# Sharing one-hot construction between two engines, and a new interleaving of gather turns, pair and weight splits, and first-layer matmuls

A Trainium2 kernel in raw Bass, reviewed for correctness before it was run.

## The reference

~~~python
import numpy as np
import jax
import jax.numpy as jnp
def _softmax(x, axis=-1):
    return jax.nn.softmax(x, axis=axis)
def _gelu(x):
    return jax.nn.gelu(x, approximate=True)
def _silu(x):
    return jax.nn.silu(x)
def _sigmoid(x):
    return jax.nn.sigmoid(x)
def _layernorm(x, axis=-1, eps=1e-05):
    m = jnp.mean(x, axis=axis, keepdims=True)
    v = jnp.var(x, axis=axis, keepdims=True)
    return (x - m) / jnp.sqrt(v + eps)
def _scatter_add(tgt, idx, src, axis=0):
    return tgt.at[idx].add(src)
def _segment_sum(src, seg, n):
    return jax.ops.segment_sum(src, seg, n)
kernel_name = 'mk_dlrm_tower_d1_rec_r8_f4e223'
def setup_inputs(seed: int=0):
    np.random.seed(seed)
    _w = jnp.asarray
    def _rec_inputs():
        import jax
        import jax.numpy as jnp
        _tk = jax.random.key(seed)
        ids = jnp.stack([jax.random.randint(jax.random.fold_in(_tk, 200 + f), (512,), 0, v, jnp.int32) for f, v in enumerate([1000, 1250, 1000, 125000, 1000, 12500, 1000, 1000, 1000, 1000, 1250, 1000, 1000, 1250, 1000, 12500, 12500, 1250, 12500, 1000, 1250, 1250, 1250, 1250, 1000, 12500])], axis=1)
        tbl_0 = 0.05 * jax.random.normal(jax.random.fold_in(_tk, 500 + 0), (1000, 128), jnp.float32)
        tbl_1 = 0.05 * jax.random.normal(jax.random.fold_in(_tk, 500 + 1), (1250, 128), jnp.float32)
        tbl_2 = 0.05 * jax.random.normal(jax.random.fold_in(_tk, 500 + 2), (1000, 128), jnp.float32)
        tbl_3 = 0.05 * jax.random.normal(jax.random.fold_in(_tk, 500 + 3), (125000, 128), jnp.float32)
        tbl_4 = 0.05 * jax.random.normal(jax.random.fold_in(_tk, 500 + 4), (1000, 128), jnp.float32)
        tbl_5 = 0.05 * jax.random.normal(jax.random.fold_in(_tk, 500 + 5), (12500, 128), jnp.float32)
        tbl_6 = 0.05 * jax.random.normal(jax.random.fold_in(_tk, 500 + 6), (1000, 128), jnp.float32)
        tbl_7 = 0.05 * jax.random.normal(jax.random.fold_in(_tk, 500 + 7), (1000, 128), jnp.float32)
        tbl_8 = 0.05 * jax.random.normal(jax.random.fold_in(_tk, 500 + 8), (1000, 128), jnp.float32)
        tbl_9 = 0.05 * jax.random.normal(jax.random.fold_in(_tk, 500 + 9), (1000, 128), jnp.float32)
        tbl_10 = 0.05 * jax.random.normal(jax.random.fold_in(_tk, 500 + 10), (1250, 128), jnp.float32)
        tbl_11 = 0.05 * jax.random.normal(jax.random.fold_in(_tk, 500 + 11), (1000, 128), jnp.float32)
        tbl_12 = 0.05 * jax.random.normal(jax.random.fold_in(_tk, 500 + 12), (1000, 128), jnp.float32)
        tbl_13 = 0.05 * jax.random.normal(jax.random.fold_in(_tk, 500 + 13), (1250, 128), jnp.float32)
        tbl_14 = 0.05 * jax.random.normal(jax.random.fold_in(_tk, 500 + 14), (1000, 128), jnp.float32)
        tbl_15 = 0.05 * jax.random.normal(jax.random.fold_in(_tk, 500 + 15), (12500, 128), jnp.float32)
        tbl_16 = 0.05 * jax.random.normal(jax.random.fold_in(_tk, 500 + 16), (12500, 128), jnp.float32)
        tbl_17 = 0.05 * jax.random.normal(jax.random.fold_in(_tk, 500 + 17), (1250, 128), jnp.float32)
        tbl_18 = 0.05 * jax.random.normal(jax.random.fold_in(_tk, 500 + 18), (12500, 128), jnp.float32)
        tbl_19 = 0.05 * jax.random.normal(jax.random.fold_in(_tk, 500 + 19), (1000, 128), jnp.float32)
        tbl_20 = 0.05 * jax.random.normal(jax.random.fold_in(_tk, 500 + 20), (1250, 128), jnp.float32)
        tbl_21 = 0.05 * jax.random.normal(jax.random.fold_in(_tk, 500 + 21), (1250, 128), jnp.float32)
        tbl_22 = 0.05 * jax.random.normal(jax.random.fold_in(_tk, 500 + 22), (1250, 128), jnp.float32)
        tbl_23 = 0.05 * jax.random.normal(jax.random.fold_in(_tk, 500 + 23), (1250, 128), jnp.float32)
        tbl_24 = 0.05 * jax.random.normal(jax.random.fold_in(_tk, 500 + 24), (1000, 128), jnp.float32)
        tbl_25 = 0.05 * jax.random.normal(jax.random.fold_in(_tk, 500 + 25), (12500, 128), jnp.float32)
        _rk = jax.random.fold_in(_tk, 7)
        r_dense_features = -0.000520686 + 1.00062 * jax.random.normal(jax.random.fold_in(_rk, 101), (512, 128), jnp.float32)
        W_top1 = 0.0405887 * jax.random.normal(jax.random.fold_in(_tk, 801), (607, 512), jnp.float32)
        W_top2 = 0.0441942 * jax.random.normal(jax.random.fold_in(_tk, 802), (512, 256), jnp.float32)
        W_top3 = 0.0625 * jax.random.normal(jax.random.fold_in(_tk, 803), (256, 1), jnp.float32)
        b_top1 = jnp.zeros((512,), jnp.float32)
        b_top2 = jnp.zeros((256,), jnp.float32)
        return (r_dense_features, ids, tbl_0, tbl_1, tbl_2, tbl_3, tbl_4, tbl_5, tbl_6, tbl_7, tbl_8, tbl_9, tbl_10, tbl_11, tbl_12, tbl_13, tbl_14, tbl_15, tbl_16, tbl_17, tbl_18, tbl_19, tbl_20, tbl_21, tbl_22, tbl_23, tbl_24, tbl_25, W_top1, b_top1, W_top2, b_top2, W_top3)
    r_dense_features, ids, tbl_0, tbl_1, tbl_2, tbl_3, tbl_4, tbl_5, tbl_6, tbl_7, tbl_8, tbl_9, tbl_10, tbl_11, tbl_12, tbl_13, tbl_14, tbl_15, tbl_16, tbl_17, tbl_18, tbl_19, tbl_20, tbl_21, tbl_22, tbl_23, tbl_24, tbl_25, W_top1, b_top1, W_top2, b_top2, W_top3 = _rec_inputs()
    def _L0_rec_setup():
        import jax, jax.numpy as jnp
        import numpy as np
        F = 26
        N = F + 1
        _TRIU_I, _TRIU_J = np.triu_indices(N, k=1)
        key = jax.random.key(seed)
        k1, k2 = jax.random.split(key)
        B, D = (2048, 128)
        dense_features = jax.random.normal(k1, (B, D), dtype=jnp.float32)
        sparse_features = jax.random.normal(k2, (B, F, D), dtype=jnp.float32)
        return {'dense_features': dense_features, 'sparse_features': sparse_features}
    _L0_rec_all = _L0_rec_setup()
    _L0_rec_in = {k: v for k, v in _L0_rec_all.items() if k in ()}
    del _L0_rec_all
    return {'r_dense_features': r_dense_features, 'ids': ids, 'tbl_0': tbl_0, 'tbl_1': tbl_1, 'tbl_2': tbl_2, 'tbl_3': tbl_3, 'tbl_4': tbl_4, 'tbl_5': tbl_5, 'tbl_6': tbl_6, 'tbl_7': tbl_7, 'tbl_8': tbl_8, 'tbl_9': tbl_9, 'tbl_10': tbl_10, 'tbl_11': tbl_11, 'tbl_12': tbl_12, 'tbl_13': tbl_13, 'tbl_14': tbl_14, 'tbl_15': tbl_15, 'tbl_16': tbl_16, 'tbl_17': tbl_17, 'tbl_18': tbl_18, 'tbl_19': tbl_19, 'tbl_20': tbl_20, 'tbl_21': tbl_21, 'tbl_22': tbl_22, 'tbl_23': tbl_23, 'tbl_24': tbl_24, 'tbl_25': tbl_25, 'W_top1': W_top1, 'b_top1': b_top1, 'W_top2': W_top2, 'b_top2': b_top2, 'W_top3': W_top3}
def reference(r_dense_features, ids, tbl_0, tbl_1, tbl_2, tbl_3, tbl_4, tbl_5, tbl_6, tbl_7, tbl_8, tbl_9, tbl_10, tbl_11, tbl_12, tbl_13, tbl_14, tbl_15, tbl_16, tbl_17, tbl_18, tbl_19, tbl_20, tbl_21, tbl_22, tbl_23, tbl_24, tbl_25, W_top1, b_top1, W_top2, b_top2, W_top3):
    import jax
    import jax.numpy as jnp
    def _L0_rec_ref(dense_features, sparse_features):
        import jax, jax.numpy as jnp
        import numpy as np
        F = 26
        N = F + 1
        _TRIU_I, _TRIU_J = np.triu_indices(N, k=1)
        combined = jnp.concatenate([dense_features[:, None, :], sparse_features], axis=1)
        interactions = jnp.einsum('bnd,bmd->bnm', combined, combined)
        interactions_flat = interactions[:, _TRIU_I, _TRIU_J]
        return jnp.concatenate([dense_features, interactions_flat], axis=1)
    e = jnp.stack([tbl_0[ids[:, 0]], tbl_1[ids[:, 1]], tbl_2[ids[:, 2]], tbl_3[ids[:, 3]], tbl_4[ids[:, 4]], tbl_5[ids[:, 5]], tbl_6[ids[:, 6]], tbl_7[ids[:, 7]], tbl_8[ids[:, 8]], tbl_9[ids[:, 9]], tbl_10[ids[:, 10]], tbl_11[ids[:, 11]], tbl_12[ids[:, 12]], tbl_13[ids[:, 13]], tbl_14[ids[:, 14]], tbl_15[ids[:, 15]], tbl_16[ids[:, 16]], tbl_17[ids[:, 17]], tbl_18[ids[:, 18]], tbl_19[ids[:, 19]], tbl_20[ids[:, 20]], tbl_21[ids[:, 21]], tbl_22[ids[:, 22]], tbl_23[ids[:, 23]], tbl_24[ids[:, 24]], tbl_25[ids[:, 25]]], axis=1)
    z = _L0_rec_ref(r_dense_features, e)
    z = z.reshape(z.shape[0], -1)
    h = jnp.concatenate([z, r_dense_features], axis=1)
    h = jnp.maximum(h @ W_top1 + b_top1, 0.0)
    h = jnp.maximum(h @ W_top2 + b_top2, 0.0)
    y = h @ W_top3
    return y
_drawn_inputs = setup_inputs
def setup_inputs(seed=0):
    import zlib
    import numpy as np
    out = dict(_drawn_inputs(seed))
    spreads = {'b_top1': (0.0, 0.1), 'b_top2': (0.0, 0.1)}
    factors = {}
    for name, (base, spread) in spreads.items():
        noise = np.random.default_rng([zlib.crc32(name.encode()), seed]).standard_normal(out[name].shape)
        drawn = base * np.exp(spread * noise) if base else spread * noise
        out[name] = jnp.asarray(drawn.astype(out[name].dtype))
    for name, factor in factors.items():
        out[name] = (out[name] * factor).astype(out[name].dtype)
    return out
~~~

## The kernel before

This version passed the check below.

~~~python
from contextlib import ExitStack
import concourse.bass as bass
from concourse import mybir
F32 = mybir.dt.float32
F32R = mybir.dt.float32r
F16 = mybir.dt.float16
I32 = mybir.dt.int32
U32 = mybir.dt.uint32
ALU = mybir.AluOpType
ACT = mybir.ActivationFunctionType
P = 128
QUAD = 32
ONE_HOT = (0, 2, 4, 6, 7, 8, 9)
def runs(fields):
    out, i = [], 0
    while i < len(fields):
        step = fields[i + 1] - fields[i] if i + 1 < len(fields) else 1
        n = 1
        while i + n < len(fields) and fields[i + n] - fields[i + n - 1] == step:
            n += 1
        out.append((i, fields[i], step, n))
        i += n
    return out
def dlrm_tower(nc, dense, ids, tables, w_top1, b_top1, w_top2, b_top2, w_top3, out):
    B, D = dense.shape
    F = ids.shape[1]
    N = F + 1
    T = B // P
    H1, H2 = w_top1.shape[1], w_top2.shape[1]
    O1, O2 = H1 // P, H2 // P
    M = N - 1
    CH = -(-M // (P // QUAD))
    NQ = P // QUAD
    assert D == P and B == T * P and N <= QUAD
    gathered = [f for f in range(F) if f not in ONE_HOT]
    groups = [gathered[i:i + 4] for i in range(0, len(gathered), 4)]
    NG = len(groups)
    S = len(ONE_HOT)
    TP = [max(p for p in range(1, P + 1) if tables[f].shape[0] % p == 0) for f in ONE_HOT]
    TC = [tables[f].shape[0] // p for f, p in zip(ONE_HOT, TP)]
    assert max(tables[f].shape[0] for f in ONE_HOT) <= 2048
    TPX, TCX = max(TP), max(TC)
    C1 = CH + 1
    BATCHES = ((0, T - 1), (T - 1, T))
    BW = max(b - a for a, b in BATCHES) * P
    HALF = P // 2
    SPAN = 8
    GANGS = P // (4 * SPAN)
    with ExitStack() as ctx:
        def sb(name, shape, dt):
            return ctx.enter_context(nc.sbuf_tensor(name, shape, dt))
        def ps(name, shape, dt):
            return ctx.enter_context(nc.psum_tensor(name, shape, dt))
        def sem(name):
            return ctx.enter_context(nc.semaphore(name))
        ids_i = sb("ids_i", [P, T, F], I32)
        ids_h = sb("ids_h", [P, T, F], F16)
        ident = sb("ident", [P, P], F32)
        ident_h = sb("ident_h", [P, P], F16)
        row_i = sb("row_i", [P, TCX], I32)
        row_of = {tc: sb(f"row_of{tc}", [P, tc], F32) for tc in sorted(set(TC))}
        row_of_i = {tc: sb(f"row_of_i{tc}", [P, tc], I32) for tc in sorted(set(TC))}
        dense_r = sb("dense_r", [P, T, D], F32)
        dense_t = sb("dense_t", [P, B], F32)
        dense_hi = sb("dense_hi", [P, BW], F32R)
        dense_lo = sb("dense_lo", [P, BW], F32R)
        rows = sb("rows", [P, 2, len(gathered), D], F32)
        table = sb("table", [TPX, 2, TCX, D], F32)
        table_hi = sb("table_hi", [TPX, 2, TCX, D], F32R)
        table_lo = sb("table_lo", [TPX, 2, TCX, D], F32R)
        ids_bc = sb("ids_bc", [P, 2, B], F32)
        one_hot = sb("one_hot", [P, 2, TCX, B], F32R)
        assert B == H1 and TCX == C1 and O2 == 2
        w1_hi, w1_lo = one_hot[:, 0], one_hot[:, 1]
        vecs_t = sb("vecs_t", [P, T, P, QUAD], F32)
        pairs = sb("pairs", [P, CH, P], F32)
        pairs_hi = sb("pairs_hi", [P, CH, BW], F32R)
        pairs_lo = sb("pairs_lo", [P, CH, BW], F32R)
        w1_pair = sb("w1_pair", [P, CH, H1], F32)
        w1_d = sb("w1_d", [P, 2, H1], F32)
        w2 = sb("w2", [P, O1, H2], F32)
        w3 = sb("w3", [P, O2], F32)
        b1 = sb("b1", [P, O1], F32)
        b2 = sb("b2", [P, O2], F32)
        h1 = sb("h1", [P, O1, BW], F32)
        h2 = ids_bc[:, :, 0:BW]
        y = sb("y", [1, P, T], F32)
        turned = [ps(f"turned{i}", [P, 4, P], F32) for i in range(2)]
        gram = [ps(f"gram{i}", [P, SPAN, P], F32) for i in range(2)]
        acc = [ps(f"acc{i}", [P, B], F32) for i in range(2)]
        ids_landed = sem("ids_landed")
        dense_landed = sem("dense_landed")
        table_landed = [sem(f"table_landed{s}") for s in range(S)]
        group_landed = [[sem(f"group_landed{t}_{j}") for j in range(NG)] for t in range(T)]
        w1_landed = sem("w1_landed")
        rest_landed = sem("rest_landed")
        ident_zero = sem("ident_zero")
        ident_ready = sem("ident_ready")
        iota_ready = sem("iota_ready")
        consts_ready = sem("consts_ready")
        pads_ready = sem("pads_ready")
        w1_zero = sem("w1_zero")
        w1_ready = sem("w1_ready")
        acc_ready = sem("acc_ready")
        acc_kept = sem("acc_kept")
        hi_ready = sem("hi_ready")
        lo_ready = sem("lo_ready")
        hot_ready = sem("hot_ready")
        turned_ready = sem("turned_ready")
        kept_act = sem("kept_act")
        kept_dve = sem("kept_dve")
        gram_ready = sem("gram_ready")
        moved_act = sem("moved_act")
        moved_dve = sem("moved_dve")
        pairs_hi_ready = sem("pairs_hi_ready")
        pairs_split = sem("pairs_split")
        w1_hi_ready = sem("w1_hi_ready")
        w1_lo_ready = sem("w1_lo_ready")
        dense_split = sem("dense_split")
        out_written = sem("out_written")
        uses = [("dense", None, None)] + [("hot", s, None) for s in range(S)]
        uses += [("group", t, j) for t in range(T) for j in range(NG)]
        number = {u: n for n, u in enumerate(uses)}
        by_act = [u[0] != "group" or n % 2 == 0 for n, u in enumerate(uses)]
        kept = {}
        for n, u in enumerate(uses):
            same = by_act[:n + 1].count(by_act[n])
            kept[n] = (kept_act if by_act[n] else kept_dve, same)
        acc_uses = [("ids", s, None) for s in range(S)]
        for a in range(len(BATCHES)):
            acc_uses += [("one", a, o) for o in range(O1)] + [("two", a, o) for o in range(O2)] + [("three", a, 0)]
        acc_number = {u: n for n, u in enumerate(acc_uses)}
        layers = [[u for u in acc_uses if u[1] == a and u[0] != "ids"] for a in range(len(BATCHES))]
        steps = [("turn", 0, j) for j in range(NG)]
        for t in range(T - 1):
            for k in range(max(GANGS, NG)):
                if k < GANGS:
                    steps.append(("gram", t, k))
                if t < T - 2 and k < NG:
                    steps.append(("turn", t + 1, k))
        early, late = layers[0][:-1], layers[0][-1:]
        for i, u in enumerate(early):
            steps.append(u)
            if i < NG - 1:
                steps.append(("turn", T - 1, i))
        steps.append(("turn", T - 1, NG - 1))
        steps += [("gram", T - 1, 0)] + late + [("gram", T - 1, k) for k in range(1, GANGS)] + layers[1]
        assert sorted(x for x in steps if x[0] == "turn") == [("turn", t, j) for t in range(T) for j in range(NG)]
        def vec_slots(t, n, step, count):
            v = vecs_t[:, t].rearrange("d b n -> d n b")
            return v[:, n:n + step * (count - 1) + 1:step, :]
        def gram_block(s, q, w, g):
            col = s * M + q * CH
            return gram[g % 2][QUAD * s:QUAD * s + QUAD, :, col:col + w].rearrange("n k c -> n c k")
        def pair_place(s, q, w, g):
            b = g % GANGS * SPAN * 4
            return pairs[QUAD * q:QUAD * q + QUAD, 0:w, b + s:b + 4 * SPAN:4]
        def w1_chunk(c):
            return w1_pair[:, c, :] if c < CH else w1_d[:, 0, :]
        block = ctx.enter_context(nc.Block())
        @block.sync
        def _(sp):
            sp.dma_start(ids_i[:], ids.rearrange("(p t) f -> p t f", t=T)).then_inc(ids_landed, 16)
            def load_table(s):
                src = tables[ONE_HOT[s]].rearrange("(p c) d -> p c d", c=TC[s])
                cut = TP[s] // 16 * 16
                if s >= 2:
                    sp.wait_ge(hi_ready, s - 1)
                    sp.wait_ge(lo_ready, s - 1)
                sp.dma_start(table[0:cut, s % 2, 0:TC[s], :], src[0:cut]).then_inc(table_landed[s], 16)
                sp.dma_start(table[cut:TP[s], s % 2, 0:TC[s], :], src[cut:TP[s]]).then_inc(table_landed[s], 16)
            def load_w1(m):
                q, c = divmod(m, CH)
                first = D + m * N - m * (m + 1) // 2
                sp.dma_start(w1_pair[QUAD * q + m + 1:QUAD * q + N, c, :],
                             w_top1[first:first + N - 1 - m, :]).then_inc(w1_landed, 16)
            load_table(0)
            sp.dma_start(dense_r[:], dense.rearrange("(p t) d -> p t d", t=T)).then_inc(dense_landed, 16)
            for s in range(1, 4):
                load_table(s)
            sp.wait_ge(w1_zero, 1)
            per = -(-M // (S - 4))
            for s in range(4, S):
                for m in range(per * (s - 4), min(M, per * (s - 3))):
                    load_w1(m)
                load_table(s)
            sp.dma_start(w1_d[:, 0, :], w_top1[0:D, :]).then_inc(w1_landed, 16)
            sp.dma_start(w1_d[:, 1, :], w_top1[w_top1.shape[0] - D:, :]).then_inc(w1_landed, 16)
            sp.dma_start(w2[:], w_top2.rearrange("(c p) n -> p c n", p=P)).then_inc(rest_landed, 16)
            with nc.allow_non_contiguous_dma(reason="biases and a column, one element per partition"):
                sp.dma_start(b1[:], b_top1.rearrange("(c p) -> p c", p=P)).then_inc(rest_landed, 16)
                sp.dma_start(b2[:], b_top2.rearrange("(c p) -> p c", p=P)).then_inc(rest_landed, 16)
                sp.dma_start(w3[:], w_top3.rearrange("(c p) o -> p (c o)", p=P)).then_inc(rest_landed, 16)
            sp.wait_ge(acc_kept, len(acc_uses))
            sp.dma_start(out.rearrange("(a b) o -> a (b o)", a=1),
                         y[:].rearrange("a p t -> a (p t)")).then_inc(out_written, 16)
            sp.wait_ge(out_written, 16)
        @block.gpsimd
        def _(pool):
            pool.memset(ident[:], 0.0).then_inc(ident_zero, 1)
            pool.wait_ge(ident_zero, 1)
            pool.affine_select(out=ident[:], in_=ident[:], compare_op=ALU.not_equal, fill=1.0, base=0,
                               pattern=[[-1, P]], channel_multiplier=1).then_inc(ident_ready, 1)
            for tc in sorted(row_of):
                pool.iota(row_of_i[tc][:], pattern=[[1, tc]], base=0, channel_multiplier=tc).then_inc(iota_ready, 1)
            pool.wait_ge(ids_landed, 16)
            at = {f: i for i, f in enumerate(gathered)}
            for t in range(T):
                for j, group in enumerate(groups):
                    if t >= 2:
                        pool.wait_ge(turned_ready, number["group", t - 2, j] + 1)
                    for f in group:
                        pool.indirect_dma_start(
                            rows[:, t % 2, at[f], :], None, tables[f],
                            bass.IndirectOffsetOnAxis(ap=ids_i[:, t, f:f + 1].bitcast(U32), axis=0),
                        ).then_inc(group_landed[t][j], 16)
        @block.vector
        def _(dve):
            dve.wait_ge(iota_ready, len(row_of))
            for tc in sorted(row_of):
                nc.vector.tensor_copy(row_of[tc][:], row_of_i[tc][:])
            dve.wait_ge(ident_ready, 1)
            nc.vector.tensor_copy(ident_h[:], ident[:])
            dve.wait_ge(ids_landed, 16)
            nc.vector.tensor_scalar(ids_h[:], ids_i[:], 2047.0, None, ALU.min).then_inc(consts_ready, 1)
            dve.wait_ge(consts_ready, 1)
            for s in range(S):
                dve.wait_ge(acc_kept, s + 1)
                if s >= 2:
                    dve.wait_ge(turned_ready, number["hot", s - 2, None] + 1)
                for c in range(TC[s]):
                    nc.vector.tensor_scalar(one_hot[0:TP[s], s % 2, c, :], ids_bc[0:TP[s], s % 2, :],
                                            row_of[TC[s]][0:TP[s], c:c + 1], None,
                                            ALU.is_equal).then_inc(hot_ready, 1)
                    if c == 3:
                        dve.wait_ge(hi_ready, s + 1)
                        nc.vector.tensor_tensor(table_lo[0:TP[s], s % 2, 0:TC[s], :],
                                                table[0:TP[s], s % 2, 0:TC[s], :],
                                                table_hi[0:TP[s], s % 2, 0:TC[s], :],
                                                ALU.subtract).then_inc(lo_ready, 1)
            dve.wait_ge(kept_act, 1)
            nc.vector.tensor_copy(dense_hi[:], dense_t[:, 0:BW]).then_inc(dense_split, 1)
            dve.wait_ge(dense_split, 1)
            nc.vector.tensor_tensor(dense_lo[:], dense_t[:, 0:BW], dense_hi[:], ALU.subtract).then_inc(dense_split, 1)
            def split_pairs(t, half):
                src = pairs[:, :, half * HALF:half * HALF + HALF]
                at = t * P + half * HALF
                hi, lo = pairs_hi[:, :, at:at + HALF], pairs_lo[:, :, at:at + HALF]
                dve.wait_ge(moved_act, GANGS * t + 2 * half + 2)
                dve.wait_ge(moved_dve, GANGS * t + 2 * half + 2)
                nc.vector.tensor_copy(hi, src).then_inc(pairs_hi_ready, 1)
                dve.wait_ge(pairs_hi_ready, 2 * t + half + 1)
                nc.vector.tensor_tensor(lo, src, hi, ALU.subtract).then_inc(pairs_split, 1)
            def turned_kept(t, j):
                n = number["group", t, j]
                if not by_act[n]:
                    dve.wait_ge(turned_ready, n + 1)
                    for at, f, step, count in runs(groups[j]):
                        last = nc.vector.tensor_copy(vec_slots(t, f + 1, step, count),
                                                     turned[n % 2][:, at:at + count, :])
                    last.then_inc(kept_dve, 1)
            def pairs_moved(t, k):
                g = GANGS * t + k
                dve.wait_ge(gram_ready, g + 1)
                if k == 0 and t:
                    dve.wait_ge(pairs_split, 2 * t)
                for s in (2, 3):
                    for q in range(NQ):
                        w = min(CH, M - CH * q)
                        last = nc.vector.tensor_copy(pair_place(s, q, w, g), gram_block(s, q, w, g))
                last.then_inc(moved_dve, 1)
                if k % 2 and t < T - 1:
                    split_pairs(t, k // 2)
                if g == 0:
                    dve.wait_ge(w1_landed, 16 * (M + 2))
                    nc.vector.tensor_tensor(w1_d[:, 0, :], w1_d[:, 0, :], w1_d[:, 1, :],
                                            ALU.add).then_inc(w1_ready, 1)
                c = g - 3
                if 0 <= c < C1:
                    dve.wait_ge(w1_hi_ready, c + 1)
                    nc.vector.tensor_tensor(w1_lo[:, c, :], w1_chunk(c), w1_hi[:, c, :],
                                            ALU.subtract).then_inc(w1_lo_ready, 1)
            for kind, a, i in steps:
                if kind == "turn":
                    turned_kept(a, i)
                elif kind == "gram":
                    pairs_moved(a, i)
        @block.scalar
        def _(act):
            def keep(n):
                kind, a, j = uses[n]
                act.wait_ge(turned_ready, n + 1)
                if kind == "dense":
                    for t in range(T):
                        nc.scalar.activation(vec_slots(t, 0, 1, 1), turned[n % 2][:, t:t + 1, :], ACT.Copy)
                    last = nc.scalar.activation(dense_t[:].rearrange("d (t b) -> d t b", t=T), turned[n % 2][:], ACT.Copy)
                elif kind == "hot":
                    v = vecs_t[:, :, :, ONE_HOT[a] + 1]
                    last = nc.scalar.activation(v, turned[n % 2][:], ACT.Copy)
                else:
                    for at, f, step, count in runs(groups[j]):
                        last = nc.scalar.activation(vec_slots(a, f + 1, step, count),
                                                    turned[n % 2][:, at:at + count, :], ACT.Copy)
                last.then_inc(kept_act, 1)
            def spread_kept(s):
                act.wait_ge(acc_ready, s + 1)
                if s >= 2:
                    act.wait_ge(hot_ready, sum(TC[:s - 1]))
                nc.scalar.activation(ids_bc[:, s % 2, :], acc[s % 2][:], ACT.Copy).then_inc(acc_kept, 1)
            def table_high(s):
                act.wait_ge(table_landed[s], 32)
                if s >= 2:
                    act.wait_ge(turned_ready, number["hot", s - 2, None] + 1)
                nc.scalar.activation(table_hi[0:TP[s], s % 2, 0:TC[s], :], table[0:TP[s], s % 2, 0:TC[s], :],
                                     ACT.Copy).then_inc(hi_ready, 1)
            spread_kept(0)
            table_high(0)
            keep(0)
            spread_kept(1)
            table_high(1)
            act.wait_ge(ident_ready, 1)
            for c in range(CH):
                last = nc.scalar.activation(w1_pair[:, c, :].rearrange("p (a b) -> p a b", b=P),
                                            ident[:].rearrange("p (a b) -> p a b", a=1).to_broadcast([P, H1 // P, P]),
                                            ACT.Copy, scale=0.0)
            last.then_inc(w1_zero, 1)
            for s in range(1, S):
                keep(number["hot", s - 1, None])
                if s + 1 < S:
                    spread_kept(s + 1)
                    table_high(s + 1)
                if s == 1:
                    for t in range(T):
                        nc.scalar.activation(vecs_t[:, t, :, N:QUAD], ident[:].rearrange("p (a b) -> p b a", a=1).to_broadcast([P, P, QUAD - N]),
                                             ACT.Copy, scale=0.0)
                    last = nc.scalar.activation(pairs[P - QUAD:P, M - CH * (NQ - 1):CH, :],
                                                ident[P - QUAD:P, :].rearrange("p (a b) -> p a b", a=1).to_broadcast([QUAD, NQ * CH - M, P]),
                                                ACT.Copy, scale=0.0)
                    last.then_inc(pads_ready, 1)
            keep(number["hot", S - 1, None])
            def layer_kept(kind, batch, o):
                n = acc_number[kind, batch, o]
                first, end = BATCHES[batch]
                w = (end - first) * P
                act.wait_ge(acc_ready, n + 1)
                if kind == "one":
                    last = nc.scalar.activation(h1[:, o, 0:w], acc[n % 2][:, 0:w], ACT.Relu, bias=b1[:, o:o + 1])
                elif kind == "two":
                    last = nc.scalar.activation(h2[:, o, 0:w], acc[n % 2][:, 0:w], ACT.Relu, bias=b2[:, o:o + 1])
                else:
                    last = nc.scalar.activation(y[0:1, :, first:end],
                                                acc[n % 2][0:1, 0:w].rearrange("a (t p) -> a p t", p=P), ACT.Copy)
                last.then_inc(acc_kept, 1)
            act.wait_ge(rest_landed, 64)
            def pairs_moved(t, k):
                g = GANGS * t + k
                act.wait_ge(gram_ready, g + 1)
                if k == 0 and t:
                    act.wait_ge(pairs_split, 2 * t)
                for s in (0, 1):
                    for q in range(NQ):
                        w = min(CH, M - CH * q)
                        last = nc.scalar.activation(pair_place(s, q, w, g), gram_block(s, q, w, g), ACT.Copy)
                last.then_inc(moved_act, 1)
                if g == 0:
                    act.wait_ge(turned_ready, number["hot", S - 1, None] + 1)
                    act.wait_ge(w1_landed, 16 * (M + 2))
                if g < C1:
                    if g == CH:
                        act.wait_ge(w1_ready, 1)
                    nc.scalar.activation(w1_hi[:, g, :], w1_chunk(g), ACT.Copy).then_inc(w1_hi_ready, 1)
            for kind, a, i in steps:
                if kind == "turn":
                    if by_act[number["group", a, i]]:
                        keep(number["group", a, i])
                elif kind == "gram":
                    pairs_moved(a, i)
                else:
                    layer_kept(kind, a, i)
        @block.tensor
        def _(pe):
            def bank_free(n):
                if n >= 2:
                    pe.wait_ge(*kept[n - 2])
            def spread_ids(s):
                if s >= 2:
                    pe.wait_ge(acc_kept, s - 1)
                for t in range(T):
                    col = ids_h[:, t, ONE_HOT[s]:ONE_HOT[s] + 1]
                    last = nc.tensor.matmul(acc[s % 2][:, t * P:t * P + P], col.to_broadcast([P, P]), ident_h[:],
                                            start=True, stop=True)
                last.then_inc(acc_ready, 1)
            pe.wait_ge(consts_ready, 1)
            spread_ids(0)
            pe.wait_ge(ident_ready, 1)
            pe.wait_ge(dense_landed, 16)
            for t in range(T):
                last = nc.tensor.transpose(turned[0][:, t, :], dense_r[:, t, :], ident[:])
            last.then_inc(turned_ready, 1)
            def layer(kind, batch, o):
                n = acc_number[kind, batch, o]
                first, end = BATCHES[batch]
                w = (end - first) * P
                oc = slice(o * P, o * P + P)
                pe.wait_ge(acc_kept, n - 1)
                if kind == "one":
                    if batch == 0 and o == 0:
                        pe.wait_ge(pairs_split, 2 * end)
                        pe.wait_ge(w1_lo_ready, C1)
                        pe.wait_ge(dense_split, 2)
                    if batch == 1 and o == 0:
                        pe.wait_ge(moved_act, GANGS * T)
                        pe.wait_ge(moved_dve, GANGS * T)
                    for c in range(C1):
                        if batch == 1:
                            x = pairs[:, c, :] if c < CH else dense_t[:, first * P:end * P]
                            last = nc.tensor.matmul(acc[n % 2][:, 0:w], w1_chunk(c)[:, oc], x,
                                                    start=(c == 0), stop=(c == C1 - 1))
                            continue
                        if c < CH:
                            x_hi, x_lo = pairs_hi[:, c, :], pairs_lo[:, c, :]
                        else:
                            x_hi, x_lo = dense_hi[:], dense_lo[:]
                        nc.tensor.matmul(acc[n % 2][:, 0:w], w1_hi[:, c, oc], x_hi, start=(c == 0), stop=False)
                        nc.tensor.matmul(acc[n % 2][:, 0:w], w1_hi[:, c, oc], x_lo, start=False, stop=False)
                        last = nc.tensor.matmul(acc[n % 2][:, 0:w], w1_lo[:, c, oc], x_hi,
                                                start=False, stop=(c == C1 - 1))
                elif kind == "two":
                    if o == 0:
                        pe.wait_ge(acc_kept, n)
                    for c in range(O1):
                        last = nc.tensor.matmul(acc[n % 2][:, 0:w], w2[:, c, oc], h1[:, c, 0:w],
                                                start=(c == 0), stop=(c == O1 - 1))
                else:
                    pe.wait_ge(acc_kept, n)
                    for c in range(O2):
                        last = nc.tensor.matmul(acc[n % 2][0:1, 0:w], w3[:, c:c + 1], h2[:, c, 0:w],
                                                start=(c == 0), stop=(c == O2 - 1))
                last.then_inc(acc_ready, 1)
            for s in range(S):
                if s + 1 < S:
                    spread_ids(s + 1)
                n = number["hot", s, None]
                bank_free(n)
                for part in (table_hi, table_lo):
                    for c in range(TC[s]):
                        if part is table_hi:
                            pe.wait_ge(hot_ready, sum(TC[:s]) + c + 1)
                        if c == 0:
                            pe.wait_ge(hi_ready if part is table_hi else lo_ready, s + 1)
                        last = nc.tensor.matmul(turned[n % 2][:], part[0:TP[s], s % 2, c, :],
                                                one_hot[0:TP[s], s % 2, c, :],
                                                start=(c == 0 and part is table_hi),
                                                stop=(c == TC[s] - 1 and part is table_lo))
                last.then_inc(turned_ready, 1)
            at = {f: i for i, f in enumerate(gathered)}
            def turn(t, j):
                n = number["group", t, j]
                bank_free(n)
                pe.wait_ge(group_landed[t][j], 16 * len(groups[j]))
                for i, f in enumerate(groups[j]):
                    last = nc.tensor.transpose(turned[n % 2][:, i, :], rows[:, t % 2, at[f], :], ident[:])
                last.then_inc(turned_ready, 1)
            def gram_products(t, k):
                g = GANGS * t + k
                if k == 0:
                    n = number["group", t, NG - 1]
                    pe.wait_ge(*kept[n])
                    pe.wait_ge(*kept[n - 1])
                if g == 0:
                    pe.wait_ge(kept_act, S + 1)
                    pe.wait_ge(pads_ready, 1)
                if g >= 2:
                    pe.wait_ge(moved_act, g - 1)
                    pe.wait_ge(moved_dve, g - 1)
                for i in range(SPAN):
                    first = (k * SPAN + i) * 4
                    four = vecs_t[:, t, first:first + 4, :]
                    last = nc.tensor.matmul(gram[g % 2][:, i, 0:4 * M].rearrange("n (s m) -> n s m", m=M),
                                            four.rearrange("d s n -> d (s n)"), four[:, :, 0:M],
                                            start=True, stop=True)
                last.then_inc(gram_ready, 1)
            pe.wait_ge(rest_landed, 64)
            for kind, a, i in steps:
                if kind == "turn":
                    turn(a, i)
                elif kind == "gram":
                    gram_products(a, i)
                else:
                    layer(kind, a, i)
def kernel(**inputs):
    import numpy as _np
    import concourse.bacc as _bacc
    from concourse import mybir as _mybir
    from concourse.bass_utils import run_bass_kernel_spmd as _run
    nc = _bacc.Bacc("TRN2", target_bir_lowering=False, num_devices=1)
    arrays, aps = {}, {}
    for name, value in inputs.items():
        a = _np.ascontiguousarray(value)
        arrays[f"in_{name}"] = a
        aps[name] = nc.dram_tensor(f"in_{name}", a.shape, _mybir.dt.from_np(a.dtype), kind="ExternalInput").ap()
    batch, fields = arrays["in_ids"].shape
    out = nc.dram_tensor("out_y", (batch, 1), _mybir.dt.float32, kind="ExternalOutput").ap()
    dlrm_tower(nc, aps["r_dense_features"], aps["ids"], [aps[f"tbl_{f}"] for f in range(fields)],
               aps["W_top1"], aps["b_top1"], aps["W_top2"], aps["b_top2"], aps["W_top3"], out)
    r = _run(nc, [arrays], core_ids=[0])
    return r.results[0]["out_y"]
~~~

## The change

The change takes work off the Vector engine and keeps TensorE fed. The last one-hot column of each table moves to ScalarE, built exactly as relu(1 - (row - id)^2). The hi/lo splits of pairs and the lo part of the weights become steps of their own, the pair splits issued one gang later, so that they do not delay PSUM evacuation. The first layer starts with the dense chunk, so it can begin before the last pairs are split.

~~~diff
--- before.py
+++ after.py
@@ -59,8 +59,9 @@
         ident_h = sb("ident_h", [P, P], F16)
         row_i = sb("row_i", [P, TCX], I32)
         row_of = {tc: sb(f"row_of{tc}", [P, tc], F32) for tc in sorted(set(TC))}
         row_of_i = {tc: sb(f"row_of_i{tc}", [P, tc], I32) for tc in sorted(set(TC))}
+        square = sb("square", [P, B], F32)
         dense_r = sb("dense_r", [P, T, D], F32)
         dense_t = sb("dense_t", [P, B], F32)
         dense_hi = sb("dense_hi", [P, BW], F32R)
         dense_lo = sb("dense_lo", [P, BW], F32R)
@@ -105,8 +106,10 @@
         acc_kept = sem("acc_kept")
         hi_ready = sem("hi_ready")
         lo_ready = sem("lo_ready")
         hot_ready = sem("hot_ready")
+        hot_square = sem("hot_square")
+        hot_ready_act = sem("hot_ready_act")
         turned_ready = sem("turned_ready")
         kept_act = sem("kept_act")
         kept_dve = sem("kept_dve")
         gram_ready = sem("gram_ready")
@@ -130,22 +133,26 @@
         for a in range(len(BATCHES)):
             acc_uses += [("one", a, o) for o in range(O1)] + [("two", a, o) for o in range(O2)] + [("three", a, 0)]
         acc_number = {u: n for n, u in enumerate(acc_uses)}
         layers = [[u for u in acc_uses if u[1] == a and u[0] != "ids"] for a in range(len(BATCHES))]
+        turns_after = {k: [j for j in range(NG) if min(GANGS - 2, j * (GANGS - 1) // NG) == k] for k in range(GANGS)}
         steps = [("turn", 0, j) for j in range(NG)]
+        splits = []
         for t in range(T - 1):
-            for k in range(max(GANGS, NG)):
-                if k < GANGS:
-                    steps.append(("gram", t, k))
-                if t < T - 2 and k < NG:
-                    steps.append(("turn", t + 1, k))
-        early, late = layers[0][:-1], layers[0][-1:]
-        for i, u in enumerate(early):
-            steps.append(u)
-            if i < NG - 1:
-                steps.append(("turn", T - 1, i))
-        steps.append(("turn", T - 1, NG - 1))
-        steps += [("gram", T - 1, 0)] + late + [("gram", T - 1, k) for k in range(1, GANGS)] + layers[1]
+            for k in range(GANGS):
+                steps.append(("gram", t, k))
+                if t < T - 2:
+                    steps += [("turn", t + 1, j) for j in turns_after[k]]
+                steps += splits
+                g = GANGS * t + k
+                splits = [("split", t, k // 2)] if k % 2 else []
+                if 0 <= g - 2 < C1:
+                    splits.append(("weights", g - 2, None))
+        steps += splits + [("turn", T - 1, 0)]
+        for j, u in zip(range(1, NG), layers[0]):
+            steps += [u, ("turn", T - 1, j)]
+        steps += layers[0][NG - 1:-1] + [("gram", T - 1, 0), layers[0][-1]]
+        steps += [("gram", T - 1, k) for k in range(1, GANGS)] + layers[1]
         assert sorted(x for x in steps if x[0] == "turn") == [("turn", t, j) for t in range(T) for j in range(NG)]
         def vec_slots(t, n, step, count):
             v = vecs_t[:, t].rearrange("d b n -> d n b")
             return v[:, n:n + step * (count - 1) + 1:step, :]
@@ -154,8 +161,10 @@
             return gram[g % 2][QUAD * s:QUAD * s + QUAD, :, col:col + w].rearrange("n k c -> n c k")
         def pair_place(s, q, w, g):
             b = g % GANGS * SPAN * 4
             return pairs[QUAD * q:QUAD * q + QUAD, 0:w, b + s:b + 4 * SPAN:4]
+        def hot_by_dve(s):
+            return sum(TC[:s]) - s
         def w1_chunk(c):
             return w1_pair[:, c, :] if c < CH else w1_d[:, 0, :]
         block = ctx.enter_context(nc.Block())
         @block.sync
@@ -227,9 +236,9 @@
             for s in range(S):
                 dve.wait_ge(acc_kept, s + 1)
                 if s >= 2:
                     dve.wait_ge(turned_ready, number["hot", s - 2, None] + 1)
-                for c in range(TC[s]):
+                for c in range(TC[s] - 1):
                     nc.vector.tensor_scalar(one_hot[0:TP[s], s % 2, c, :], ids_bc[0:TP[s], s % 2, :],
                                             row_of[TC[s]][0:TP[s], c:c + 1], None,
                                             ALU.is_equal).then_inc(hot_ready, 1)
                     if c == 3:
@@ -268,24 +277,25 @@
                     for q in range(NQ):
                         w = min(CH, M - CH * q)
                         last = nc.vector.tensor_copy(pair_place(s, q, w, g), gram_block(s, q, w, g))
                 last.then_inc(moved_dve, 1)
-                if k % 2 and t < T - 1:
-                    split_pairs(t, k // 2)
                 if g == 0:
                     dve.wait_ge(w1_landed, 16 * (M + 2))
                     nc.vector.tensor_tensor(w1_d[:, 0, :], w1_d[:, 0, :], w1_d[:, 1, :],
                                             ALU.add).then_inc(w1_ready, 1)
-                c = g - 3
-                if 0 <= c < C1:
-                    dve.wait_ge(w1_hi_ready, c + 1)
-                    nc.vector.tensor_tensor(w1_lo[:, c, :], w1_chunk(c), w1_hi[:, c, :],
-                                            ALU.subtract).then_inc(w1_lo_ready, 1)
+            def split_weights(c):
+                dve.wait_ge(w1_hi_ready, c + 1)
+                nc.vector.tensor_tensor(w1_lo[:, c, :], w1_chunk(c), w1_hi[:, c, :],
+                                        ALU.subtract).then_inc(w1_lo_ready, 1)
             for kind, a, i in steps:
                 if kind == "turn":
                     turned_kept(a, i)
                 elif kind == "gram":
                     pairs_moved(a, i)
+                elif kind == "split":
+                    split_pairs(a, i)
+                elif kind == "weights":
+                    split_weights(a)
         @block.scalar
         def _(act):
             def keep(n):
                 kind, a, j = uses[n]
@@ -304,21 +314,37 @@
                 last.then_inc(kept_act, 1)
             def spread_kept(s):
                 act.wait_ge(acc_ready, s + 1)
                 if s >= 2:
-                    act.wait_ge(hot_ready, sum(TC[:s - 1]))
+                    act.wait_ge(hot_ready, hot_by_dve(s - 1))
                 nc.scalar.activation(ids_bc[:, s % 2, :], acc[s % 2][:], ACT.Copy).then_inc(acc_kept, 1)
+            def hot_last(s):
+                c = TC[s] - 1
+                act.wait_ge(acc_kept, s + 1)
+                if s == 0:
+                    act.wait_ge(consts_ready, 1)
+                if s >= 2:
+                    act.wait_ge(turned_ready, number["hot", s - 2, None] + 1)
+                if s:
+                    act.wait_ge(hot_ready_act, s)
+                nc.scalar.activation(square[0:TP[s], :], ids_bc[0:TP[s], s % 2, :], ACT.Square, scale=-1.0,
+                                     bias=row_of[TC[s]][0:TP[s], c:c + 1]).then_inc(hot_square, 1)
+                act.wait_ge(hot_square, s + 1)
+                nc.scalar.activation(one_hot[0:TP[s], s % 2, c, :], square[0:TP[s], :], ACT.Relu,
+                                     scale=-1.0, bias=1.0).then_inc(hot_ready_act, 1)
             def table_high(s):
                 act.wait_ge(table_landed[s], 32)
                 if s >= 2:
                     act.wait_ge(turned_ready, number["hot", s - 2, None] + 1)
                 nc.scalar.activation(table_hi[0:TP[s], s % 2, 0:TC[s], :], table[0:TP[s], s % 2, 0:TC[s], :],
                                      ACT.Copy).then_inc(hi_ready, 1)
             spread_kept(0)
             table_high(0)
+            hot_last(0)
             keep(0)
             spread_kept(1)
             table_high(1)
+            hot_last(1)
             act.wait_ge(ident_ready, 1)
             for c in range(CH):
                 last = nc.scalar.activation(w1_pair[:, c, :].rearrange("p (a b) -> p a b", b=P),
                                             ident[:].rearrange("p (a b) -> p a b", a=1).to_broadcast([P, H1 // P, P]),
@@ -328,8 +354,9 @@
                 keep(number["hot", s - 1, None])
                 if s + 1 < S:
                     spread_kept(s + 1)
                     table_high(s + 1)
+                    hot_last(s + 1)
                 if s == 1:
                     for t in range(T):
                         nc.scalar.activation(vecs_t[:, t, :, N:QUAD], ident[:].rearrange("p (a b) -> p b a", a=1).to_broadcast([P, P, QUAD - N]),
                                              ACT.Copy, scale=0.0)
@@ -374,9 +401,9 @@
                     if by_act[number["group", a, i]]:
                         keep(number["group", a, i])
                 elif kind == "gram":
                     pairs_moved(a, i)
-                else:
+                elif kind in ("one", "two", "three"):
                     layer_kept(kind, a, i)
         @block.tensor
         def _(pe):
             def bank_free(n):
@@ -403,29 +430,29 @@
                 w = (end - first) * P
                 oc = slice(o * P, o * P + P)
                 pe.wait_ge(acc_kept, n - 1)
                 if kind == "one":
-                    if batch == 0 and o == 0:
-                        pe.wait_ge(pairs_split, 2 * end)
-                        pe.wait_ge(w1_lo_ready, C1)
-                        pe.wait_ge(dense_split, 2)
-                    if batch == 1 and o == 0:
-                        pe.wait_ge(moved_act, GANGS * T)
-                        pe.wait_ge(moved_dve, GANGS * T)
-                    for c in range(C1):
+                    for c in (CH, *range(CH)):
+                        if o == 0 and batch == 0 and c == CH:
+                            pe.wait_ge(w1_lo_ready, C1)
+                            pe.wait_ge(dense_split, 2)
+                        if o == 0 and batch == 0 and c == 0:
+                            pe.wait_ge(pairs_split, 2 * end)
+                        if o == 0 and batch == 1 and c == 0:
+                            pe.wait_ge(moved_act, GANGS * T)
+                            pe.wait_ge(moved_dve, GANGS * T)
+                        begin, done = c == CH, c == CH - 1
                         if batch == 1:
                             x = pairs[:, c, :] if c < CH else dense_t[:, first * P:end * P]
-                            last = nc.tensor.matmul(acc[n % 2][:, 0:w], w1_chunk(c)[:, oc], x,
-                                                    start=(c == 0), stop=(c == C1 - 1))
+                            last = nc.tensor.matmul(acc[n % 2][:, 0:w], w1_chunk(c)[:, oc], x, start=begin, stop=done)
                             continue
                         if c < CH:
                             x_hi, x_lo = pairs_hi[:, c, :], pairs_lo[:, c, :]
                         else:
                             x_hi, x_lo = dense_hi[:], dense_lo[:]
-                        nc.tensor.matmul(acc[n % 2][:, 0:w], w1_hi[:, c, oc], x_hi, start=(c == 0), stop=False)
+                        nc.tensor.matmul(acc[n % 2][:, 0:w], w1_hi[:, c, oc], x_hi, start=begin, stop=False)
                         nc.tensor.matmul(acc[n % 2][:, 0:w], w1_hi[:, c, oc], x_lo, start=False, stop=False)
-                        last = nc.tensor.matmul(acc[n % 2][:, 0:w], w1_lo[:, c, oc], x_hi,
-                                                start=False, stop=(c == C1 - 1))
+                        last = nc.tensor.matmul(acc[n % 2][:, 0:w], w1_lo[:, c, oc], x_hi, start=False, stop=done)
                 elif kind == "two":
                     if o == 0:
                         pe.wait_ge(acc_kept, n)
                     for c in range(O1):
@@ -443,10 +470,12 @@
                 n = number["hot", s, None]
                 bank_free(n)
                 for part in (table_hi, table_lo):
                     for c in range(TC[s]):
-                        if part is table_hi:
-                            pe.wait_ge(hot_ready, sum(TC[:s]) + c + 1)
+                        if part is table_hi and c < TC[s] - 1:
+                            pe.wait_ge(hot_ready, hot_by_dve(s) + c + 1)
+                        elif part is table_hi:
+                            pe.wait_ge(hot_ready_act, s + 1)
                         if c == 0:
                             pe.wait_ge(hi_ready if part is table_hi else lo_ready, s + 1)
                         last = nc.tensor.matmul(turned[n % 2][:], part[0:TP[s], s % 2, c, :],
                                                 one_hot[0:TP[s], s % 2, c, :],
@@ -485,9 +514,9 @@
                 if kind == "turn":
                     turn(a, i)
                 elif kind == "gram":
                     gram_products(a, i)
-                else:
+                elif kind in ("one", "two", "three"):
                     layer(kind, a, i)
 def kernel(**inputs):
     import numpy as _np
     import concourse.bacc as _bacc
~~~

## The check

The check is the build for the chip, then a run in the instruction-level simulator with its race detector on. The run must end, and the outputs must be finite and agree with the reference within bounds. The ways it can end:

A. it passes
B. a data race: two accesses to the same memory (SBUF, PSUM or DRAM) that nothing orders, a PSUM bank conflict among them
C. a semaphore race: a wait that different increments can meet, or an increment or clear that is not ordered with a wait and can change what the wait sees
D. deadlock or hang: instructions wait on each other for ever, whether the build finds the cycle, the simulator stops, or the run times out
E. NaN or inf turns up in an output or on the way
F. wrong values: finite, but they differ from the reference by more than the check allows
G. a read of memory that was never written or still holds another tile's data, or an access out of bounds
H. the build refuses the kernel: no space, an operand or instruction that the hardware rules do not allow, or a check of the builder such as low-precision accumulation
I. the chip stops the program with an error

## The review, before the run

Constants: T=4, GANGS=4, NG=5, CH=7, C1=8, S=7. Every one-hot table has 1000 rows, so TP=125 and TC=8.

**One-hot on two engines.**
- DVE now raises `hot_ready` 7 times per table. `hot_by_dve(s)` is 8s - s = 7s, and PE waits for 7s+c+1 with c<7, so the counts agree.
- Column 7 is covered by `pe.wait_ge(hot_ready_act, s + 1)`.
- `spread_kept(s)` waits for 7(s-1), which covers DVE's reads of `ids_bc` for table s-2. ACT's own Square read has finished through `act.wait_ge(hot_square, s + 1)`.
- `square` is reused only after `act.wait_ge(hot_ready_act, s)`.
- The `one_hot` slot is reused only after `turned_ready` for hot s-2. `row_of` is covered by `consts_ready`.
- The ACT order (spread, table_high, hot_last, keep) makes no cycle with PE or DVE.
- Numerics: ids up to 999 give squares below 2^24, so the result is exactly 0 or 1. `bias=1.0` needs the builder to accept that constant, which is a small risk.

**SBUF.** `square` adds 2048 bytes per partition. Summing every `sb(...)` gives 212,976 bytes unpadded. The Trainium skill's SBUF page gives 224 KiB less 16 KiB of DMA scratch, about 212,992 bytes. Only 16 bytes are spare, so allocator rounding or built-in constants could make the build refuse. PSUM is unchanged at eight banks.

**First layer.** The order `(CH, *range(CH))` sets start at c==7 and stop at c==6, one group per accumulator. Waits for `w1_lo_ready`, `dense_split` and `pairs_split` precede first use. Weight splits run at g=3..10 for c=0..7, after the matching `w1_hi`. This part is sound.

**The step list.** `turns_after` is {0:[0,1], 1:[2,3], 2:[4], 3:[]}, and every turn appears once. `splits` is appended after the next gang's gram. Expanded around the first block boundary:
- gram(0,1), turns, nothing pending; pending becomes split(0,0)
- gram(0,2), turn, split(0,0); pending becomes weights 0
- gram(0,3), weights 0; pending becomes split(0,1), weights 1
- gram(1,0), turns, split(0,1), weights 1

So split(0,1) is issued after gram(1,0). Before the change, `split_pairs(t, k // 2)` ran inside `pairs_moved(0, 3)`, ahead of gram(1,0).

The guard in DVE's `pairs_moved` was not changed: `if k == 0 and t: dve.wait_ge(pairs_split, 2 * t)`. At t=1, k=0 it asks for `pairs_split` >= 2. Only DVE's `split_pairs` raises that semaphore, once per call. Only split(0,0) has run, so the value is 1. The second increment lies behind this wait in DVE's own in-order stream, so DVE can never reach it.

ACT stops at the same guard in its own `pairs_moved(1, 0)`. With four gangs moved, PE can run gram_products for g=4 and g=5. It then blocks at g=6 on `moved_act` and `moved_dve` >= 5. SP waits on `acc_kept` for ever.

The same inversion returns at gram(2,0), which needs 4 while split(1,1) comes later. At t=3 the pending split is flushed by `steps += splits + ...` before gram(3,0), so that boundary is fine.

The data did not need this order. Gang 0 of a block writes only columns 0-31 of `pairs`, in the half that split(t-1,0) has already read. A wait for 2t-1 at k==0 and 2t at k==2 would match the new order. No such edit is present.

The least trusted place is the `pairs_split` guard in `pairs_moved` against the delayed `split` steps. The hang is certain once the kernel builds. The one thing that can precede it is the SBUF limit.

A 2%, B 2%, C 1%, D 68%, E 1%, F 1%, G 1%, H 23%, I 1%.

Forecast: D

## The result

The version was refused by the build.

~~~text
AssertionError: ran out of SBUF while allocating tensor y (dt.float32[1, 128, 4]); need 2048B, have 1824B (base=227520, top=229344)
  line 533, in kernel: dlrm_tower(nc, aps["r_dense_features"], aps["ids"], [aps[f"tbl_{f}"] for f in range(fields)],
  line 88, in dlrm_tower: y = sb("y", [1, P, T], F32)
  line 51, in sb: return ctx.enter_context(nc.sbuf_tensor(name, shape, dt))
~~~

## The repair

A later version passed the same check. Against the failing version:

~~~diff
--- before.py
+++ after.py
@@ -60,7 +60,6 @@
         row_i = sb("row_i", [P, TCX], I32)
         row_of = {tc: sb(f"row_of{tc}", [P, tc], F32) for tc in sorted(set(TC))}
         row_of_i = {tc: sb(f"row_of_i{tc}", [P, tc], I32) for tc in sorted(set(TC))}
-        square = sb("square", [P, B], F32)
         dense_r = sb("dense_r", [P, T, D], F32)
         dense_t = sb("dense_t", [P, B], F32)
         dense_hi = sb("dense_hi", [P, BW], F32R)
@@ -84,6 +83,7 @@
         b1 = sb("b1", [P, O1], F32)
         b2 = sb("b2", [P, O2], F32)
         h1 = sb("h1", [P, O1, BW], F32)
+        square = h1[:].rearrange("p o b -> p (o b)")[:, 0:B]
         h2 = ids_bc[:, :, 0:BW]
         y = sb("y", [1, P, T], F32)
         turned = [ps(f"turned{i}", [P, 4, P], F32) for i in range(2)]
@@ -271,8 +271,8 @@
             def pairs_moved(t, k):
                 g = GANGS * t + k
                 dve.wait_ge(gram_ready, g + 1)
-                if k == 0 and t:
-                    dve.wait_ge(pairs_split, 2 * t)
+                if k % 2 == 0 and t:
+                    dve.wait_ge(pairs_split, 2 * (t - 1) + k // 2 + 1)
                 for s in (2, 3):
                     for q in range(NQ):
                         w = min(CH, M - CH * q)
@@ -382,8 +382,8 @@
             def pairs_moved(t, k):
                 g = GANGS * t + k
                 act.wait_ge(gram_ready, g + 1)
-                if k == 0 and t:
-                    act.wait_ge(pairs_split, 2 * t)
+                if k % 2 == 0 and t:
+                    act.wait_ge(pairs_split, 2 * (t - 1) + k // 2 + 1)
                 for s in (0, 1):
                     for q in range(NQ):
                         w = min(CH, M - CH * q)
~~~

## Which parts matter

Each of these was run through the same check:

- only the part of the repair at lines 87 to 87 (from `h2 = ids_bc[:, :, 0:BW]`) of the failing version: was refused by the build, as before
- only the part of the repair at lines 274 to 275 (from `if k == 0 and t:`) of the failing version: was refused by the build, as before
- only the part of the repair at lines 385 to 386 (from `if k == 0 and t:`) of the failing version: was refused by the build, as before
- the repair without its part at lines 63 to 63 (from `square = sb("square", [P, B], F32)`) of the failing version: was refused by the build, as before
- the repair without its part at lines 274 to 275 (from `if k == 0 and t:`) of the failing version: deadlocked ("DeadlockException: Deadlock detected! / simulate(): machine quiescent with 14 timeline(s) still parked — deadlock: /   core 0 I-112: parked on SemWait { wait: SyncWait { sync_type: semaphore, id: 139, ant_name: Some("acc_kept"), wait_mode: sem_ge_imm, wait_value: Some(21), wait_reg: None }, receive_overhead_ns: 0 }")
- the repair without its part at lines 385 to 386 (from `if k == 0 and t:`) of the failing version: passed the check

## Why

The refusal comes from one line: `square = sb("square", [P, B], F32)`. It adds 512 fp32 values, 2048 bytes per partition, to an SBUF that was almost full.

**Arithmetic.** The declarations from `ids_i` to `h1` sum to 210,928 bytes per partition as written, with `square` included. The last allocation, `y = sb("y", [1, P, T], F32)`, needs another 2048 even though it occupies only one partition, so the total is 212,976.

The message reports `base=227520` and `top=229344`, which leaves 1824 bytes against the 2048 needed: 224 short. If `square` is taken out of that account, the base is 225,472 and 3872 bytes remain. `y` then fits with 1824 spare. The earlier version therefore had room for 1824 more bytes, and the change asked for 2048.

**Where the margin went.** 224 KiB is 229,376 bytes, so `top` lies 32 below it. `base` exceeds the declared 210,928 by 16,592, which is 16 KiB plus 208. The 16 KiB matches the DMA scratch. Rounding each row up to 32 bytes would add 16 for `ids_h`, 24 for `w3`, 16 for `b1` and 24 for `b2`, 80 in all. That rounding is an inference, and the other 128 bytes are not explained by anything printed. The result does not depend on the split.

**What the repair does.** It deletes the allocation and adds `square = h1[:].rearrange("p o b -> p (o b)")[:, 0:B]`. `h1` holds 4 × 384 = 1536 values per partition, so the 512-value view fits.

This is a cure. `square` is last read by the Relu in `hot_last` for the seventh table. `h1` is first written in `layer_kept`, later in ScalarE's order. PE waits for `hot_ready_act` before that table's last hi-part matmul, and only later issues the first-layer matmuls whose `acc_ready` the `h1` write waits for. The full repair passed.

The runs agree. Leaving the line 63 allocation in place was refused, and adding only the view was refused too, because the allocation still stood. Removing the allocation without adding the view was not run; by reading, the name `square` would then be undefined.

**A second fault behind the first.** The two edits to the `pairs_split` guard have no part in the refusal; either one alone was refused as before. The edit to DVE's guard removes a separate deadlock.

In DVE's step order gram(1,0) comes first and split(0,1) follows it. The waiter, at gram(1,0), is `if k == 0 and t: dve.wait_ge(pairs_split, 2 * t)`, which asks for 2. Only split(0,0) has run, so the value is 1. The holder is the later split(0,1) in the same stream, so DVE waits for its own later increment.

The repair without that edit deadlocked. The parked wait it prints, `acc_kept` at 21, is SP's final `sp.wait_ge(acc_kept, len(acc_uses))`: 7 + 2 × 7 = 21. The new guard asks for 2t-1 at k=0 and 2t at k=2, which matches the half of `pairs` each gang overwrites.

The same edit to ScalarE's guard is not needed to pass, since the repair without it passed. The old ScalarE guard only waits longer, for splits that DVE can by then reach.

Not settled: the source of the unexplained 128 bytes. The `bias=1.0` call is not it, since the build stopped at line 88, before the line of `hot_last` that passes that constant was reached.

## On a chip

The build refused the kernel, so no program exists to run on a chip. The limit itself is real memory: the Trainium skill's SBUF page gives trn2 224 KiB active per partition, less 16 KiB of DMA scratch. The declared bytes alone would just fit that, so the 224 missing bytes come from what the builder adds or holds back beyond the declarations, and nothing shown says what a chip would do if they were ignored.

## The review in hindsight

The review named the cause but chose another letter. It summed the declarations correctly to 212,976 and wrote: "Only 16 bytes are spare, so allocator rounding or built-in constants could make the build refuse." It then left H at 23% and forecast D, although it also noted that the SBUF limit could come first.

The margin was not worked further. The code has rows of 208, 8, 16 and 8 bytes (`ids_h`, `w3`, `b1`, `b2`). Rounding to 16 bytes would already use all 16 spare bytes, and rounding to 32 would add 80. A limit taken as "about 212,992" could not carry a margin of 16; the tool's `top` alone is 32 lower. Since a build refusal precedes any run, that near-zero margin should have outweighed a later hang, however certain.

The deadlock analysis was right about the cause of a second fault: the run without DVE's guard edit deadlocked, and the proposed 2t-1 and 2t counts are those of the repair. One detail was off: by reading, PE would not reach g=6. It would stop before that at turn(2,2), where `bank_free` waits for ScalarE's `keep` of turn(2,0), which lies behind ScalarE's guard. The runs add another: "ACT stops at the same guard" is true of the failing version, but the old ScalarE guard does no harm alone, because the repair without that edit passed.

## What to carry to other kernels

When a change adds an on-chip buffer, sum every allocation per partition, counting a one-partition tensor at its full row, and treat a margin of a few bytes as a refusal until padding and reserved space are accounted for. Look for a buffer whose lifetime does not overlap the new one as a candidate to view instead, as `square` does with `h1`, and check that waits order the last access of one before the first access of the other. A build refusal can hide a run-time fault, so when a step is moved later in an in-order stream, recount every wait on its semaphore in that same stream.
